# A change to a kernel

A Trainium2 kernel in Tile for eight cores. Each change is traced through the code before it is run; then its result is given, and at the end why.

## The inputs

From the reference program:

~~~python
kernel_name = 'mk_seq_postln_d1_jaxref_r4_711e97'
~~~

The reference program's inputs, by name, type and shape, before any split over the cores:

~~~text
L0_attn_x: bfloat16 [2, 2048, 256]
L0_attn_Wq: bfloat16 [256, 512]
L0_attn_Wk: bfloat16 [256, 512]
L0_attn_Wv: bfloat16 [256, 256]
L0_attn_Wo: bfloat16 [256, 256]
L0_attn_lambda_q1: bfloat16 [16]
L0_attn_lambda_k1: bfloat16 [16]
L0_attn_lambda_q2: bfloat16 [16]
L0_attn_lambda_k2: bfloat16 [16]
L0_attn_gamma: bfloat16 [256]
L0_attn_beta: bfloat16 [256]
L0_ffn_rn_g: bfloat16 [256]
L0_ffn_rn_b: bfloat16 [256]
L0_ffn_router_w: bfloat16 [8, 256]
L0_ffn_router_b: bfloat16 [8]
L0_ffn_ln_g: bfloat16 [8, 256]
L0_ffn_ln_b: bfloat16 [8, 256]
L0_ffn_w1: bfloat16 [8, 256, 1024]
L0_ffn_b1: bfloat16 [8, 1024]
L0_ffn_w2: bfloat16 [8, 1024, 256]
L0_ffn_b2: bfloat16 [8, 256]
~~~

## The kernel

This version passes the check below.

~~~python
import math
import numpy as np
import concourse.bass as bass
import concourse.tile as tile
from concourse import mybir
F32 = mybir.dt.float32
BF = mybir.dt.bfloat16
I32 = mybir.dt.int32
U32 = mybir.dt.uint32
ALU = mybir.AluOpType
ACT = mybir.ActivationFunctionType
AX = mybir.AxisListType
PSUM = bass.MemoryType.PSUM
N_CORES = 8
B, S, D, H, E, I = 2, 2048, 256, 16, 8, 1024
HD = 16
QN = 512
NB = 4
KT = 16
CH = 3
EPS = 1e-5
LAMBDA_INIT = 0.8 - 0.6 * math.exp(-0.3 * 11)
def input_shard_spec():
    return {"L0_attn_x": ("core_a", None, None)}
def kernel(tc: tile.TileContext, ins: dict, outs: list) -> None:
    nc = tc.nc
    x = ins["L0_attn_x"]
    out = outs[0]
    g = {k.replace("L0_attn_", "").replace("L0_ffn_", ""): v for k, v in ins.items()}
    mask_np = np.zeros((128, 2), np.float32)
    for p in range(128):
        mask_np[p, (p // 16) % 2] = 1.0
    mask_d = nc.inline_tensor(mask_np, name="mask_c")
    sel_np = np.zeros((E, E, 128), np.float32)
    for e in range(E):
        sel_np[e, e, :] = 1.0 / 256.0
    sel_d = nc.inline_tensor(sel_np, name="sel_c")
    ind_np = np.zeros((128, 8), np.float32)
    for p in range(128):
        ind_np[p, p // 16] = 1.0
    ind_d = nc.inline_tensor(ind_np, name="ind_c")
    iota_d = nc.inline_tensor(np.tile(np.arange(8, dtype=np.float32), (128, 1)), name="iota_c")
    from contextlib import ExitStack
    with ExitStack() as st:
        cp = st.enter_context(tc.tile_pool(name="const", bufs=1))
        wp = st.enter_context(tc.tile_pool(name="work", bufs=2))
        pp = st.enter_context(tc.tile_pool(name="probs", bufs=4))
        psb = st.enter_context(tc.tile_pool(name="psb", bufs=1, space=PSUM))
        psm = st.enter_context(tc.tile_pool(name="psm", bufs=2, space=PSUM))
        early = ExitStack()
        ep = early.enter_context(tc.tile_pool(name="early", bufs=1))
        ew = early.enter_context(tc.tile_pool(name="earlyw", bufs=4))
        sp = early.enter_context(tc.tile_pool(name="slowp", bufs=2))
        bigc = [0]
        pcc = [0]
        BANK = 2048
        def big(nm):
            o = bigc[0] % 2 * CH
            bigc[0] += 1
            return psb.tile([128, CH * 512], F32, name=nm, tag=f"big{o}", offset=o * BANK)
        def small(nm, nb):
            o = bigc[0] % 2 * CH
            bigc[0] += 1
            return psb.tile([128, nb * 512], F32, name=nm, tag=f"sm{o}", offset=o * BANK)
        def piece():
            pcc[0] += 1
            if pcc[0] % 2 and pcc[0] < 27:
                return psb.tile([128, 512], F32, name="pc", tag="pc2", offset=2 * BANK)[:]
            return misc([128, 512], F32, "pcm")[:]
        def misc(shape, dt=F32, nm="misc"):
            return psm.tile(shape, dt, name=nm, tag="misc")
        def acct():
            return psm.tile([128, 512], F32, name="acc", tag="misc")
        def load_w(nm, cols, eng, pool):
            t = pool.tile([128, 2, cols], BF, name="w_" + nm)
            eng.dma_start(out=t[:], in_=g[nm][:, :].rearrange("(k p) c -> p k c", p=128))
            return t
        wk = load_w("Wk", 512, nc.scalar, ep)
        mask = cp.tile([128, 2], F32, name="mask")
        nc.scalar.dma_start(out=mask[:], in_=mask_d[:, :])
        wz = cp.tile([128, 512], BF, name="wz")
        nc.vector.memset(wz[:], 0.5)
        pid = nc.sync.partition_id()
        xg = []
        for j in range(4):
            t = ep.tile([128, 4, D], BF, name=f"xg{j}")
            off = ((pid + j) % 4) * 512
            nc.sync.dma_start(out=t[:], in_=x[0, bass.ds(off, 512), :].rearrange("(t p) d -> p t d", p=128))
            xg.append(t)
            if j == 0:
                wq = load_w("Wq", 512, nc.sync, ep)
                wv = load_w("Wv", 256, nc.sync, ep)
        identf = cp.tile([128, 128], F32, name="identf")
        nc.gpsimd.memset(identf[:], 0.0)
        nc.gpsimd.affine_select(out=identf[:], in_=identf[:], pattern=[[-1, 128]], compare_op=ALU.not_equal, fill=1.0, base=0, channel_multiplier=1)
        ident = cp.tile([128, 128], BF, name="ident")
        nc.vector.tensor_copy(out=ident[:], in_=identf[:])
        V = [cp.tile([128, 4, H, 32], BF, name=f"v{j}") for j in range(4)]
        for j in range(4):
            nc.gpsimd.memset(V[j][:], 0.0)
            nc.gpsimd.memset(V[j][:, :, :, HD:HD + 1], 1.0)
        ones = cp.tile([128, 128], BF, name="ones")
        nc.gpsimd.memset(ones[:], 1.0)
        nhalf = cp.tile([128, 2], F32, name="nhalf")
        nc.gpsimd.memset(nhalf[:], -0.5)
        econ = cp.tile([128, 1], F32, name="econ")
        nc.gpsimd.memset(econ[:], math.e)
        lam_in = cp.tile([128, 4, HD], BF, name="lam_in")
        for i, nm in enumerate(["lambda_q1", "lambda_k1", "lambda_q2", "lambda_k2"]):
            nc.sync.dma_start(out=lam_in[:, i, :], in_=g[nm][None, :].broadcast_to([128, HD]))
        ind = cp.tile([128, 8], BF, name="ind")
        nc.gpsimd.dma_start(out=ind[:], in_=ind_d[:, :])
        bet = cp.tile([128, D], BF, name="bet")
        nc.sync.dma_start(out=bet[:], in_=g["beta"][None, :].broadcast_to([128, D]))
        prm = cp.tile([32, D], BF, name="prm")
        nc.gpsimd.memset(prm[:], 0.0)
        nc.sync.dma_start(out=prm[0:8, :], in_=g["ln_g"][:, :])
        nc.sync.dma_start(out=prm[8:16, :], in_=g["ln_b"][:, :])
        nc.sync.dma_start(out=prm[16:24, :], in_=g["router_w"][:, :])
        nc.sync.dma_start(out=prm[24:25, :], in_=g["rn_g"][None, :])
        nc.sync.dma_start(out=prm[25:26, :], in_=g["rn_b"][None, :])
        gam = cp.tile([128, D], BF, name="gam")
        nc.sync.dma_start(out=gam[:], in_=g["gamma"][None, :].broadcast_to([128, D]))
        rb = cp.tile([128, E], BF, name="rb")
        nc.sync.dma_start(out=rb[:], in_=g["router_b"][None, :].broadcast_to([128, E]))
        wo = load_w("Wo", 256, nc.sync, cp)
        iota = cp.tile([128, 8], F32, name="iota")
        nc.sync.dma_start(out=iota[:], in_=iota_d[:, :])
        b1 = cp.tile([E, I], BF, name="b1")
        nc.sync.dma_start(out=b1[:], in_=g["b1"][:, :])
        sel = cp.tile([E, E, 128], BF, name="sel")
        nc.gpsimd.dma_start(out=sel[:], in_=sel_d[:, :, :])
        b2 = cp.tile([E, D], BF, name="b2")
        nc.sync.dma_start(out=b2[:], in_=g["b2"][:, :])
        w1 = []
        w2 = []
        for e in range(E):
            t = cp.tile([128, 2, I], BF, name=f"w1_{e}")
            nc.sync.dma_start(out=t[:], in_=g["w1"][e].rearrange("(k p) c -> p k c", p=128))
            w1.append(t)
        for e in range(E):
            t = cp.tile([128, 8, D], BF, name=f"w2_{e}")
            nc.sync.dma_start(out=t[:], in_=g["w2"][e].rearrange("(i p) d -> p i d", p=128))
            w2.append(t)
        xT = [ep.tile([128, 2, 512], BF, name=f"xT{j}") for j in range(4)]
        xb = cp.tile([128, NB, D], F32, name="xb")
        KTt = [[cp.tile([128, 512], BF, name=f"kt{m}_{j}") for j in range(4)] for m in range(4)]
        QZ = [cp.tile([128, 2, QN], BF, name=f"qz{m}") for m in range(4)]
        def transpose_x(j, split=False):
            ps = misc([128, 2, 512], BF, "xt_ps")
            for t in range(4):
                for k in range(2):
                    nc.tensor.transpose(ps[:, k, t * 128:(t + 1) * 128], xg[j][:, t, k * 128:(k + 1) * 128], ident[:])
            nc.vector.tensor_copy(out=xT[j][:], in_=ps[:])
        def q_mm(ps, m, c0, c1):
            for k in range(2):
                nc.tensor.matmul(ps, lhsT=wq[:, k, m * 128:(m + 1) * 128], rhs=xT[0][:, k, c0:c1], start=(k == 0), stop=(k == 1))
        def q_proj(m, c0, c1, ps):
            q_mm(ps, m, c0, c1)
            for s in range(2):
                nc.vector.tensor_scalar(out=QZ[m][:, s, c0:c1], in0=ps, scalar1=mask[:, s:s + 1], scalar2=None, op0=ALU.mult)
        def k_proj(ps, m, j, eng=None):
            for k in range(2):
                nc.tensor.matmul(ps, lhsT=wk[:, k, m * 128:(m + 1) * 128], rhs=xT[j][:, k, :], start=(k == 0), stop=(k == 1))
            if eng is None:
                nc.vector.tensor_copy(out=KTt[m][j][:], in_=ps)
            else:
                nc.scalar.copy(out=KTt[m][j][:], in_=ps)
        def v_proj(ps, j, h, act=False):
            for t in range(2):
                for k in range(2):
                    nc.tensor.matmul(ps[:, t * 256:(t + 1) * 256], lhsT=xT[j][:, k, (2 * h + t) * 128:(2 * h + t + 1) * 128], rhs=wv[:, k, :],
                                     start=(k == 0 and t == 0), stop=(k == 1), skip_group_check=True)
            dst = V[j][:, 2 * h:2 * h + 2, :, 0:HD]
            src = ps.rearrange("p (t h d) -> p t h d", t=2, h=H)
            if act:
                nc.scalar.copy(out=dst, in_=src)
            else:
                nc.vector.tensor_copy(out=dst, in_=src)
        ET = mybir.EngineType
        st.enter_context(tc.manual_schedule(engines={ET.PE, ET.Activation, ET.DVE}))
        def warm(ps, n):
            for _ in range(n):
                nc.tensor.matmul(ps, lhsT=wz[:, 0:128], rhs=wz[:], start=True, stop=True, skip_group_check=True)
        wps = acct()
        warm(wps[:], 9)
        transpose_x(0)
        k_proj(big("k0_ps")[:, 0:512], 0, 0, eng="act")
        q_proj(0, 0, 256, wps[:, 0:256])
        nlam = cp.tile([128, 1], F32, name="nlam")
        def lam_fn():
            prod = wp.tile([128, 2, HD], F32, name="lprod")
            lsum = wp.tile([128, 2], F32, name="lsum")
            lv = lam_in[:].rearrange("p (a b) d -> p a b d", a=2)
            nc.vector.tensor_tensor(out=prod[:], in0=lv[:, :, 0, :], in1=lv[:, :, 1, :], op=ALU.mult)
            nc.vector.tensor_reduce(out=lsum[:], in_=prod[:], axis=AX.X, op=ALU.add)
            nc.scalar.activation(out=lsum[:], in_=lsum[:], func=ACT.Exp)
            nc.vector.tensor_tensor(out=nlam[:], in0=lsum[:, 1:2], in1=lsum[:, 0:1], op=ALU.subtract)
            nc.vector.tensor_scalar(out=nlam[:], in0=nlam[:], scalar1=-LAMBDA_INIT, scalar2=None, op0=ALU.add)
        prmT = cp.tile([128, 2, 32], F32, name="prmT")
        dgb = cp.tile([128, 2, E], F32, name="dgb")
        rwT = cp.tile([128, 2, E], F32, name="rwT")
        rbias = cp.tile([128, E], F32, name="rbias")
        hold = {}
        def prep_params():
            ps = misc([128, 2, 32], BF, "prm_ps")
            for k in range(2):
                nc.tensor.transpose(ps[:, k, :], prm[:, k * 128:(k + 1) * 128], ident[0:32, 0:32])
            nc.vector.tensor_copy(out=prmT[:], in_=ps[:])
            nc.vector.tensor_tensor(out=dgb[:], in0=prmT[:, :, 8:16], in1=prmT[:, :, 0:8], op=ALU.subtract)
            nc.vector.tensor_scalar(out=dgb[:], in0=dgb[:], scalar1=1.0 / 256.0, scalar2=None, op0=ALU.mult)
            for k in range(2):
                nc.vector.tensor_scalar(out=rwT[:, k, :], in0=prmT[:, k, 16:24], scalar1=prmT[:, k, 24:25], scalar2=None, op0=ALU.mult)
            for k in range(2):
                bb = wp.tile([128, 128], F32, name="rnb_b")
                nc.vector.tensor_scalar(out=bb[:], in0=ones[:], scalar1=prmT[:, k, 25:26], scalar2=None, op0=ALU.mult)
                hold["rnb", k] = bb
        def prep_params2():
            ps = misc([128, E], F32, "rb_ps")
            for k in range(2):
                nc.tensor.matmul(ps[:], lhsT=hold["rnb", k][:], rhs=prmT[:, k, 16:24], start=(k == 0), stop=(k == 1))
            nc.vector.tensor_tensor(out=rbias[:], in0=ps[:], in1=rb[:], op=ALU.add)
            for b in range(NB):
                nc.gpsimd.tensor_tensor(out=xb[:, b, :], in0=xg[0][:, b, :], in1=bet[:], op=ALU.add)
        def prep_w1a(e):
            for k in range(2):
                bb = wp.tile([128, 128], BF, name=f"dgb_b{k}")
                nc.vector.tensor_scalar(out=bb[:], in0=ones[:], scalar1=dgb[:, k, e:e + 1], scalar2=None, op0=ALU.mult)
                hold["dgb", e, k] = bb
        def prep_w1(e, h):
            ps = misc([128, 512], F32, "beta_ps")
            for k in range(2):
                bb = hold["dgb", e, k]
                nc.tensor.matmul(ps[:], lhsT=bb[:], rhs=w1[e][:, k, h * 512:(h + 1) * 512], start=(k == 0), stop=False)
            nc.tensor.matmul(ps[:], lhsT=sel[:, e, :], rhs=b1[:, h * 512:(h + 1) * 512], start=False, stop=True)
            for k in range(2):
                sl = w1[e][:, k, h * 512:(h + 1) * 512]
                nc.vector.scalar_tensor_tensor(out=sl, in0=sl, scalar=prmT[:, k, e:e + 1], in1=ps[:], op0=ALU.mult, op1=ALU.add)
        def rsqrt(v, n):
            y = wp.tile([128, n], F32, name=f"rs_o{n}")
            nc.gpsimd.tensor_tensor(out=y[:], in0=v, in1=nhalf[:, 0:n], op=ALU.pow)
            return y[:]
        def stats(src):
            s6 = wp.tile([128, 6], F32, name="bn6")
            mv = wp.tile([128, 2], F32, name="bn2")
            nc.vector.bn_stats(out=s6[:], in_=src)
            nc.vector.bn_aggr(out=mv[:], in_=s6[:])
            return mv
        asb = [cp.tile([128, D], BF, name=f"asb{b}") for b in range(NB)]
        def fin_a(b, m, acc):
            asv = wp.tile([128, 256], F32, name="asv")
            nc.vector.tensor_copy(out=asv[:], in_=acc[:, 0:256])
            hold["asv", b, m] = asv
        def fin_b(b, m):
            asv = hold.pop(("asv", b, m))
            ps = misc([128, 2, 128], F32, "den_ps")
            for s in range(2):
                nc.tensor.transpose(ps[:, s, :], asv[:, s * 128:(s + 1) * 128], identf[:])
            av4 = ps[:].rearrange("p s (h d) -> p s h d", d=32)
            rec = wp.tile([128, 2, 4], F32, name="rec")
            nc.vector.reciprocal(out=rec[:], in_=av4[:, :, :, HD])
            nc.vector.tensor_scalar(out=rec[:, 1, :], in0=rec[:, 1, :], scalar1=nlam[:, 0:1], scalar2=None, op0=ALU.mult)
            tmp = wp.tile([128, 2, 4, HD], F32, name="atmp")
            nc.vector.tensor_tensor(out=tmp[:], in0=av4[:, :, :, 0:HD], in1=rec[:].unsqueeze(3).broadcast_to([128, 2, 4, HD]), op=ALU.mult)
            nc.vector.tensor_tensor(out=asb[b][:, m * 64:(m + 1) * 64].rearrange("p (a d) -> p a d", a=4), in0=tmp[:, 0], in1=tmp[:, 1], op=ALU.add)
            if b > 1:
                nc.vector.copy_predicated(out=asb[b][:, m * 64:(m + 1) * 64], mask=flag[:].broadcast_to([128, 64]), data=aslow[b][:, m * 64:(m + 1) * 64])
        GROUPS = [(0, 1), (2,), (3,)]
        GOF = {0: (0, 0), 1: (0, 1), 2: (1, 0), 3: (2, 0)}
        xnT = [cp.tile([128, 2, 128 * len(gr)], BF, name=f"xnT{i}") for i, gr in enumerate(GROUPS)]
        comb = [cp.tile([128, E], F32, name=f"comb{b}") for b in range(NB)]
        yac = [cp.tile([128, D], F32, name=f"yac{b}") for b in range(NB)]
        yout = [cp.tile([128, D], BF, name=f"yout{b}") for b in range(NB)]
        aslow = [cp.tile([128, D], BF, name=f"aslow{b}") for b in range(NB)]
        for b in range(NB):
            nc.gpsimd.memset(aslow[b][:], 0.0)
        red = cp.tile([8, 4, 8], F32, name="red")
        flag = cp.tile([128, 1], I32, name="flag")
        LIM = (4.0 * 60.0) ** 2
        def g_sq(m, j):
            srcs = [KTt[m][j][:]] if j < 4 else [QZ[m][:, s, :] for s in range(2)]
            for i, src in enumerate(srcs):
                sq = ew.tile([128, 512], BF, name="ksq")
                nc.gpsimd.tensor_tensor(out=sq[:], in0=src, in1=src, op=ALU.mult)
                hold["sq", m, j, i] = sq
        def g_sq2(m, j):
            ps = misc([8, 512], F32, "sq_ps")
            n = 1 if j < 4 else 2
            for i in range(n):
                nc.tensor.matmul(ps[:], lhsT=ind[:], rhs=hold["sq", m, j, i][:], start=(i == 0), stop=(i == n - 1))
            nc.vector.tensor_reduce(out=red[:, m, j:j + 1], in_=ps[:], axis=AX.X, op=ALU.max)
        def g_flag():
            bd = wp.tile([8, 4], F32, name="g_bd")
            nc.vector.tensor_reduce(out=bd[:], in_=red[:, :, 0:4], axis=AX.X, op=ALU.max)
            nc.vector.tensor_tensor(out=bd[:], in0=bd[:], in1=red[:, :, 4], op=ALU.mult)
            nc.vector.tensor_scalar(out=bd[:], in0=bd[:], scalar1=LIM, scalar2=None, op0=ALU.is_le)
            ok = wp.tile([8, 1], F32, name="g_ok")
            nc.vector.tensor_reduce(out=ok[:], in_=bd[:], axis=AX.X, op=ALU.min)
            nc.vector.tensor_scalar(out=ok[:], in0=ok[:], scalar1=-1.0, scalar2=1.0, op0=ALU.mult, op1=ALU.add)
            un = wp.tile([8, 128], BF, name="g_un")
            nc.vector.tensor_scalar(out=un[:], in0=ones[0:8, :], scalar1=ok[:, 0:1], scalar2=None, op0=ALU.mult)
            ps = misc([128, 1], F32, "fl_ps")
            nc.tensor.matmul(ps[:], lhsT=un[:], rhs=ones[0:8, 0:1], start=True, stop=True)
            nc.vector.tensor_copy(out=flag[:], in_=ps[:])
        def slow_head(ps, pt, b, m, hh, s, t0):
            rows = slice(32 * hh, 32 * hh + 32)
            h = m * 4 + hh
            qs = QZ[m][rows, s, b * 128:(b + 1) * 128]
            mx = sp.tile([128, 4], F32, name="sl_mx")
            for j in range(4):
                nc.tensor.matmul(ps[:, 0:512], lhsT=qs, rhs=KTt[m][j][rows, :], start=True, stop=True)
                nc.vector.tensor_reduce(out=mx[:, j:j + 1], in_=ps[:, 0:512], axis=AX.X, op=ALU.max)
            nm = sp.tile([128, 1], F32, name="sl_nm")
            nc.vector.tensor_reduce(out=nm[:], in_=mx[:], axis=AX.X, op=ALU.max)
            nc.vector.tensor_scalar(out=nm[:], in0=nm[:], scalar1=-0.25, scalar2=None, op0=ALU.mult)
            o = ps[:, 1024:1024 + 32]
            for j in range(4):
                nc.tensor.matmul(ps[:, 0:512], lhsT=qs, rhs=KTt[m][j][rows, :], start=True, stop=True)
                p = sp.tile([128, 512], BF, name="sl_p")
                nc.scalar.activation(out=p[:], in_=ps[:, 0:512], func=ACT.Exp, scale=0.25, bias=nm[:, 0:1])
                for t in range(4):
                    nc.tensor.transpose(pt[:, t * 128:(t + 1) * 128], p[:, t * 128:(t + 1) * 128], ident[:])
                pT = sp.tile([128, 512], BF, name="sl_pT")
                nc.vector.tensor_copy(out=pT[:], in_=pt[:])
                for t in range(4):
                    nc.tensor.matmul(o, lhsT=pT[:, t * 128:(t + 1) * 128], rhs=V[j][:, t, h, :], start=(j == 0 and t == 0), stop=(j == 3 and t == 3))
            r = sp.tile([128, 1], F32, name="sl_r")
            nc.vector.reciprocal(out=r[:], in_=ps[:, 1024 + HD:1024 + HD + 1])
            if s == 0:
                nc.vector.tensor_scalar(out=t0[:], in0=ps[:, 1024:1024 + HD], scalar1=r[:, 0:1], scalar2=None, op0=ALU.mult)
            else:
                nc.vector.tensor_scalar(out=r[:], in0=r[:], scalar1=nlam[:, 0:1], scalar2=None, op0=ALU.mult)
                nc.vector.scalar_tensor_tensor(out=aslow[b][:, h * HD:(h + 1) * HD], in0=ps[:, 1024:1024 + HD], scalar=r[:, 0:1], in1=t0[:],
                                               op0=ALU.mult, op1=ALU.add)
        def g_if():
            fv = nc.values_load(flag[0:1, 0:1], engines=[ET.PE, ET.Activation, ET.DVE])
            ps = big("sl_ps")
            pt = misc([128, 512], BF, "sl_pt")
            with tc.If(fv > 0, preferred_fallthrough_block=False):
                for b in range(NB):
                    for m in range(4):
                        for hh in range(4):
                            t0 = sp.tile([128, HD], F32, name="sl_t0")
                            for s in range(2):
                                slow_head(ps, pt, b, m, hh, s, t0)
        T = {}
        def p0(b):
            if b <= 1:
                nc.vector.copy_predicated(out=asb[b][:], mask=flag[:].broadcast_to([128, D]), data=aslow[b][:])
            ps = misc([128, 2, 128], BF, "at_ps")
            for k in range(2):
                nc.tensor.transpose(ps[:, k, :], asb[b][:, k * 128:(k + 1) * 128], ident[:])
            aT = wp.tile([128, 2, 128], BF, name="aT")
            nc.vector.tensor_copy(out=aT[:], in_=ps[:])
            T[b] = [aT]
        def p1(b):
            aT, = T[b]
            ps = misc([128, D], F32, "wo_ps")
            for k in range(2):
                nc.tensor.matmul(ps[:], lhsT=aT[:, k, :], rhs=wo[:, k, :], start=(k == 0), stop=(k == 1))
            mv = stats(ps[:])
            ve = wp.tile([128, 1], F32, name="ve")
            nc.vector.tensor_scalar(out=ve[:], in0=mv[:, 1:2], scalar1=EPS, scalar2=None, op0=ALU.add)
            r = rsqrt(ve[:], 1)
            t = wp.tile([128, D], F32, name="ln_t")
            nc.vector.scalar_tensor_tensor(out=t[:], in0=ps[:], scalar=mv[:, 0:1], in1=gam[:], op0=ALU.subtract, op1=ALU.mult)
            y = wp.tile([128, D], F32, name="ln_y")
            nc.vector.scalar_tensor_tensor(out=y[:], in0=t[:], scalar=r, in1=xb[:, b, :], op0=ALU.mult, op1=ALU.add)
            mv = stats(y[:])
            vv = wp.tile([128, 2], F32, name="vv")
            nc.vector.tensor_scalar(out=vv[:, 0:1], in0=mv[:, 1:2], scalar1=1.0 + EPS, scalar2=EPS * EPS, op0=ALU.mult, op1=ALU.add)
            nc.vector.tensor_scalar(out=vv[:, 1:2], in0=mv[:, 1:2], scalar1=EPS, scalar2=None, op0=ALU.add)
            r = rsqrt(vv[:], 2)
            xn = wp.tile([128, D], F32, name="xn")
            nc.vector.tensor_scalar(out=xn[:], in0=y[:], scalar1=mv[:, 0:1], scalar2=r[:, 0:1], op0=ALU.subtract, op1=ALU.mult)
            hid = wp.tile([128, D], F32, name="hid")
            nc.gpsimd.tensor_scalar(out=hid[:], in0=y[:], scalar1=mv[:, 0:1], scalar2=r[:, 1:2], op0=ALU.subtract, op1=ALU.mult)
            T[b] = [xn, hid]
        def p2(b):
            xn, hid = T[b]
            gi, go = GOF[b]
            ps = misc([128, 2, 128], F32, "xn_ps")
            for k in range(2):
                nc.tensor.transpose(ps[:, k, :], xn[:, k * 128:(k + 1) * 128], identf[:])
            nc.vector.tensor_scalar(out=xnT[gi][:, :, go * 128:(go + 1) * 128], in0=ps[:], scalar1=1.0, scalar2=None, op0=ALU.add)
            xnf = wp.tile([128, 2, 128], F32, name="xnf")
            nc.vector.tensor_copy(out=xnf[:], in_=ps[:])
            T[b] = [xnf, hid]
        def p3(b):
            xnf, hid = T[b]
            ps = misc([128, E], F32, "lg_ps")
            for k in range(2):
                nc.tensor.matmul(ps[:], lhsT=xnf[:, k, :], rhs=rwT[:, k, :], start=(k == 0), stop=(k == 1))
            lg = wp.tile([128, E], F32, name="lg")
            nc.vector.tensor_tensor(out=lg[:], in0=ps[:], in1=rbias[:], op=ALU.add)
            mx = wp.tile([128, 8], F32, name="mx")
            nc.vector.max(out=mx[:], in_=lg[:])
            ww = wp.tile([128, 2], F32, name="ww")
            nc.vector.tensor_tensor(out=ww[:, 1:2], in0=mx[:, 1:2], in1=mx[:, 0:1], op=ALU.subtract)
            nc.gpsimd.tensor_tensor(out=ww[:, 1:2], in0=econ[:], in1=ww[:, 1:2], op=ALU.pow)
            ix = wp.tile([128, 8], U32, name="ix")
            nc.vector.max_index(out=ix[:], in_max=mx[:], in_values=lg[:])
            ixf = wp.tile([128, 8], F32, name="ixf")
            nc.vector.tensor_copy(out=ixf[:], in_=ix[:])
            T[b] = [hid, ww, ixf]
        def p4(b):
            hid, ww, ixf = T[b]
            nc.vector.tensor_scalar(out=ww[:, 0:1], in0=ww[:, 1:2], scalar1=1.0, scalar2=None, op0=ALU.add)
            nc.vector.reciprocal(out=ww[:, 0:1], in_=ww[:, 0:1])
            nc.vector.tensor_tensor(out=ww[:, 1:2], in0=ww[:, 1:2], in1=ww[:, 0:1], op=ALU.mult)
            c2 = wp.tile([128, 8], F32, name="c2")
            nc.vector.tensor_scalar(out=comb[b][:], in0=iota[:], scalar1=ixf[:, 0:1], scalar2=ww[:, 0:1], op0=ALU.is_equal, op1=ALU.mult)
            nc.vector.tensor_scalar(out=c2[:], in0=iota[:], scalar1=ixf[:, 1:2], scalar2=ww[:, 1:2], op0=ALU.is_equal, op1=ALU.mult)
            nc.vector.tensor_tensor(out=comb[b][:], in0=comb[b][:], in1=c2[:], op=ALU.add)
            cb = wp.tile([128, E], BF, name="cb")
            nc.vector.tensor_copy(out=cb[:], in_=comb[b][:])
            T[b] = [hid, cb]
        def p5(b):
            hid, cb = T[b]
            ps = misc([E, 128], BF, "ct_ps")
            nc.tensor.transpose(ps[:], cb[:], ident[:])
            cT = wp.tile([E, 128], BF, name="cT")
            nc.vector.tensor_copy(out=cT[:], in_=ps[:])
            T[b] = [hid, cT]
        def p6(b):
            hid, cT = T[b]
            ps = misc([128, D], F32, "b2_ps")
            nc.tensor.matmul(ps[:], lhsT=cT[:], rhs=b2[:], start=True, stop=True)
            nc.vector.tensor_tensor(out=yac[b][:], in0=ps[:], in1=hid[:], op=ALU.add)
        POST = [(p0, 0), (p1, 0), (p2, 4), (p3, 5), (p4, 6), (p5, 7), (p6, 7)]
        hg = {}
        def g1(gi, c0):
            w = 128 * len(GROUPS[gi])
            per = CH * 512 // w
            pb = 512 // w
            c1 = min(64, c0 + per)
            if gi == 0 and c0 == 0:
                early.close()
                hg["pool"] = st.enter_context(tc.tile_pool(name="hgp", bufs=1))
                hg[0] = hg["pool"].tile([128, 64, 256], BF, name="hG", tag="hG")
            if gi == 1 and c0 == 0:
                hg[1] = hg[2] = hg["pool"].tile([128, 64, 256], BF, name="hG2", tag="hG")
            G = hg[gi][:, :, 0:256] if gi == 0 else hg[gi][:].rearrange("p c (u t) -> p (c u) t", u=2)[:, (gi - 1) * 64:gi * 64, :]
            ps = big("g1_ps")
            for c in range(c0, c1):
                e, i = divmod(c, 8)
                for k in range(2):
                    nc.tensor.matmul(ps[:, (c - c0) * w:(c - c0 + 1) * w], lhsT=w1[e][:, k, i * 128:(i + 1) * 128],
                                     rhs=xnT[gi][:, k, :], start=(k == 0 and (c - c0) % pb == 0), stop=(k == 1), skip_group_check=True)
            nc.scalar.activation(out=G[:, c0:c1, :].rearrange("p c t -> p (c t)"), in_=ps[:, 0:(c1 - c0) * w], func=ACT.Gelu)
            return c1
        def g1_all(gi):
            c = 0
            while c < 64:
                c = g1(gi, c)
        g2ps = {}
        def g2(b, e, half, alt=False):
            gi, go = GOF[b]
            G = hg[gi]
            if half == 0:
                g2ps[b, e] = acct()[:, 0:D] if alt else misc([128, D], F32, "g2_ps")[:]
            ps = g2ps[b, e]
            for i in range(4 * half, 4 * half + 4):
                c = e * 8 + i
                lh = G[:, c, go * 128:(go + 1) * 128] if gi == 0 else G[:].rearrange("p c (u t) -> p (c u) t", u=2)[:, (gi - 1) * 64 + c, :]
                nc.tensor.matmul(ps, lhsT=lh, rhs=w2[e][:, i, :], start=(i == 0), stop=(i == 7))
            if half == 1:
                nc.vector.scalar_tensor_tensor(out=yac[b][:], in0=ps, scalar=comb[b][:, e:e + 1], in1=yac[b][:], op0=ALU.mult, op1=ALU.add)
        from concourse.kernels.custom_comms.mesh import tile_mesh_allgather_device
        of = out[:, :, :].rearrange("n s d -> (n s) d").rearrange("(r b p) d -> p r b d", p=128, b=NB)
        def final(b):
            mv = stats(yac[b][:])
            ve = wp.tile([128, 1], F32, name="ve2")
            nc.vector.tensor_scalar(out=ve[:], in0=mv[:, 1:2], scalar1=EPS, scalar2=None, op0=ALU.add)
            r = rsqrt(ve[:], 1)
            nc.vector.tensor_scalar(out=yout[b][:], in0=yac[b][:], scalar1=mv[:, 0:1], scalar2=r, op0=ALU.subtract, op1=ALU.mult)
            ev = cp.tile([128, N_CORES, D], BF, name="every", tag="every")
            tile_mesh_allgather_device(tc, ev[:], yout[b][:], "R p f -> S p R f", replica_groups=[list(range(N_CORES))])
            nc.sync.dma_start(out=of[:, :, b, :], in_=ev[:])
        banks = [(b, 0, kp, hh) for kp in range(KT // 2) for b in range(2) for hh in range(4)]
        banks += [(b, m, kp, hh) for b in range(NB) for m in range(4) if m > 0 or b > 1 for kp in range(KT // 2) for hh in range(4)]
        NST = 68
        chunks = [banks[i:i + 2] for i in range(0, NST, 2)] + [banks[i:i + CH] for i in range(NST, len(banks), CH)]
        accs = {}
        def qk(ci):
            st2 = ci * 2 < NST
            ps = small("s_ps", 2) if st2 else big("s_ps")
            for r in range(2):
                for j, (b, m, kp, hh) in enumerate(chunks[ci]):
                    kt = 2 * kp + r
                    rows = slice(32 * hh, 32 * hh + 32)
                    nc.tensor.matmul(ps[:, j * 512 + r * 256:j * 512 + r * 256 + 256],
                                     lhsT=KTt[m][kt // 4][rows, (kt % 4) * 128:(kt % 4 + 1) * 128],
                                     rhs=QZ[m][rows, :, b * 128:(b + 1) * 128], start=True, stop=True, skip_group_check=True)
            return ps
        def exp(ci, ps):
            n = len(chunks[ci]) * 512
            p = pp.tile([128, CH * 512], BF, name="p_sb")
            nc.scalar.activation(out=p[:, 0:n], in_=ps[:, 0:n], func=ACT.Exp, scale=0.25)
            return p
        def av(ci, p):
            segs = []
            for j, (b, m, kp, hh) in enumerate(chunks[ci]):
                if not segs or segs[-1][0][1:3] != (b, m):
                    segs.append([])
                segs[-1].append((j, b, m, kp, hh))
            for seg in segs:
                av_seg(ci, p, seg)
        def av_seg(ci, p, seg):
            for r in range(2):
                for j, b, m, kp, hh in seg:
                    if (b, m) not in accs:
                        accs[(b, m)] = psb.tile([128, 512], F32, name="accx", tag="accx", offset=5 * BANK) if (b, m) == (1, 0) else acct()
                    kt = 2 * kp + r
                    o = j * 512 + r * 256
                    nc.tensor.matmul(accs[(b, m)][32 * hh:32 * hh + 32, 0:256], lhsT=V[kt // 4][:, kt % 4, m * 4 + hh, :],
                                     rhs=p[:, o:o + 256], start=(kt == 0), stop=(kt == KT - 1), skip_group_check=True)
            for j, b, m, kp, hh in seg:
                if kp == KT // 2 - 1 and hh == 3:
                    fin_a(b, m, accs[(b, m)])
                    at(ci + 2, fin_b, b, m)
        work = {}
        def at(ci, fn, *a):
            work.setdefault(ci, []).append((fn, a))
        def k_late(m, j):
            k_proj(piece(), m, j)
        def q_late(m):
            q_proj(m, 0, 512, piece())
        def q_rest():
            q_proj(0, 256, 512, piece()[:, 0:256])
        def v_late(j, h):
            v_proj(piece(), j, h)
        n0 = NST // 2
        used = set()
        def cof(bank):
            return bank // 2 if bank < NST else n0 + (bank - NST) // CH
        def lastc(b, m):
            return cof(max(i for i, k in enumerate(banks) if k[:2] == (b, m)))
        def job(t, *fns):
            while t in used:
                t += 1
            used.add(t)
            for f in fns:
                at(t, *f)
            return t
        for b in range(NB):
            for m in range(4):
                used.add(lastc(b, m) + 1)
                used.add(lastc(b, m) + 2)
        plan = [(0, v_late, 0, 0), (1, transpose_x, 1), (2, v_late, 0, 1), (3, k_late, 0, 1), (4, q_late, 1), (5, transpose_x, 2),
                (6, v_late, 1, 0), (7, k_late, 1, 0), (8, v_late, 1, 1), (9, k_late, 0, 2), (10, k_late, 1, 1), (11, transpose_x, 3),
                (12, k_late, 1, 2), (13, v_late, 2, 0), (14, lam_fn), (15, v_late, 2, 1), (16, k_late, 0, 3), (17, k_late, 1, 3), (18, q_rest),
                (19, v_late, 3, 0), (20, q_late, 2), (21, k_late, 2, 0), (22, v_late, 3, 1), (23, k_late, 2, 1), (24, k_late, 2, 2),
                (25, k_late, 2, 3), (26, q_late, 3), (27, k_late, 3, 0), (28, k_late, 3, 1), (29, k_late, 3, 2), (30, k_late, 3, 3)]
        for pl in plan:
            at(pl[0], *pl[1:])
        t = 33
        t = job(t + 1, (prep_params,))
        t = job(t + 1, (prep_params2,))
        for i in range(20):
            t = job(t + 1, (g_sq2, i // 5, i % 5))
            at(t - 3, g_sq, i // 5, i % 5)
        t = job(t + 2, (g_flag,))
        at(t + 2, g_if)
        def post(b, t):
            t = job(t, (p0, b))
            t = job(t + 1, (p1, b))
            t = job(t + 4, (p2, b))
            t2 = job(t + 1, (p3, b))
            at(t2 + 1, p4, b)
            t3 = job(t2 + 2, (p5, b))
            t3 = job(t3 + 1, (p6, b))
            return t, t3
        fin = [lastc(b, 3) + 3 for b in range(NB)]
        post(0, max(t + 3, fin[0]))
        tw = t + 3
        for e in range(E):
            at(tw, prep_w1a, e)
            for h in range(2):
                tw = job(tw + 1, (prep_w1, e, h))
        g1t, t = post(1, fin[1])
        g1t = max(g1t, tw) + 1
        pre = {g1t: [(g1_all, (0,))]}
        t = max(t, g1t) + 1
        for e in range(E):
            for bb in range(2):
                t = job(t, (g2, bb, e, 0), (g2, bb, e, 1)) + 2
        at(t, final, 0)
        at(t + 2, final, 1)
        post(2, fin[2])
        n = len(chunks)
        pend = []
        s_ps = qk(0)
        for ci in range(n):
            p = exp(ci, s_ps)
            pend.append((ci, p))
            if ci in pre:
                av(*pend.pop(0))
                for fn, a in pre[ci]:
                    fn(*a)
            if ci + 1 < n:
                s_ps = qk(ci + 1)
            if len(pend) > 1:
                av(*pend.pop(0))
            if ci in work:
                for fn, a in work.pop(ci):
                    fn(*a)
        L = NB - 1
        c = g1(1, 0)
        for pr in pend:
            av(*pr)
        c = g1(1, c)
        while work:
            for fn, a in work.pop(min(work)):
                fn(*a)
        p0(L)
        c = g1(1, c)
        p1(L)
        while c < 64:
            c = g1(1, c)
        g2(2, 0, 0, alt=True)
        g2(2, 0, 1)
        g2(2, 1, 0)
        g2(2, 1, 1)
        p2(L)
        c = g1(2, 0)
        p3(L)
        p4(L)
        c = g1(2, c)
        g2(2, 2, 0, alt=True)
        g2(2, 2, 1)
        p5(L)
        g2(2, 3, 0, alt=True)
        g2(2, 3, 1)
        p6(L)
        jobs = [(2, e) for e in range(4, E)] + [(L, e) for e in range(E)]
        i = 0
        while jobs or c < 64:
            if c < 64:
                c = g1(2, c)
            for _ in range(2):
                if jobs and (jobs[0][0] == 2 or jobs[0][1] * 8 + 8 <= c - 12 or c == 64):
                    b, e = jobs.pop(0)
                    g2(b, e, 0, alt=i % 2 == 1)
                    g2(b, e, 1)
                    i += 1
                    if (b, e) == (2, E - 1):
                        final(2)
        final(L)
~~~

## The check

Each version is built for the chip and then run in the instruction-level simulator with its race detector on. The run must end, and the outputs must be finite and agree with the reference within bounds. A version can fail by a data race, a semaphore race, a deadlock, NaN or inf, wrong values, a read of memory that it has not written, or a refusal by the build. The simulator fills memory that was never written with NaN and refuses most reads of bytes that still belong to an earlier tile. Tile gives a tile its slot at its first write; tiles of one tag take their slots in the order in which the code first writes them, while other ready work may be reordered; a deadlock over slots is found when the kernel is built. The race detector takes semaphore waits and drains, with what follows from them, as order. Queue order serves between TensorE's matmuls and transposes, except in the row-tile case below; on another engine it does not order a compute instruction's write after an earlier compute instruction's read, whatever the distance. It also counts as data races, when nothing orders them, two engines on one PSUM bank and 32-partition quadrant, reads included; two matmuls from different row tiles of one tiling mode into one bank and quadrant; and two Pool instructions in which different Q7 cores both read or both write the same 16 partitions, the cores being counted from each operand's start partition. A wait on an engine's compute instruction covers its earlier compute instructions. Most reads of SBUF or PSUM bytes last written under another tensor's name are refused, padding included.

## Change 1, to the kernel above

~~~diff
--- before.py
+++ after.py
@@ -63,11 +63,13 @@
             bigc[0] += 1
             return psb.tile([128, nb * 512], F32, name=nm, tag=f"sm{o}", offset=o * BANK)
         def piece():
-            pcc[0] += 1
-            if pcc[0] % 2 and pcc[0] < 27:
-                return psb.tile([128, 512], F32, name="pc", tag="pc2", offset=2 * BANK)[:]
             return misc([128, 512], F32, "pcm")[:]
+        inb = []
         def misc(shape, dt=F32, nm="misc"):
+            if inb:
+                n = int(np.prod(shape[1:]))
+                t = inb[0][0][0:shape[0], 512:512 + n] if dt == F32 else inb[0][1][0:shape[0], 0:n]
+                return t.rearrange("p (a b) -> p a b", a=shape[1]) if len(shape) == 3 else t
             return psm.tile(shape, dt, name=nm, tag="misc")
         def acct():
             return psm.tile([128, 512], F32, name="acc", tag="misc")
@@ -179,14 +181,17 @@
                 nc.vector.tensor_copy(out=dst, in_=src)
         ET = mybir.EngineType
         st.enter_context(tc.manual_schedule(engines={ET.PE, ET.Activation, ET.DVE}))
-        def warm(ps, n):
+        def warm(ps, w, n=1):
             for _ in range(n):
-                nc.tensor.matmul(ps, lhsT=wz[:, 0:128], rhs=wz[:], start=True, stop=True, skip_group_check=True)
+                nc.tensor.matmul(ps, lhsT=wz[:, 0:128], rhs=wz[:, 0:w], start=True, stop=True, skip_group_check=True)
         wps = acct()
-        warm(wps[:], 9)
+        dps = psb.tile([128, 512], F32, name="dps", tag="accx", offset=5 * BANK)
+        warm(dps[:], 512, 10)
         transpose_x(0)
+        warm(dps[:], 512, 3)
         k_proj(big("k0_ps")[:, 0:512], 0, 0, eng="act")
         q_proj(0, 0, 256, wps[:, 0:256])
+        warm(dps[:], 512, 4)
         nlam = cp.tile([128, 1], F32, name="nlam")
         def lam_fn():
             prod = wp.tile([128, 2, HD], F32, name="lprod")
@@ -247,15 +252,16 @@
             nc.vector.bn_aggr(out=mv[:], in_=s6[:])
             return mv
         asb = [cp.tile([128, D], BF, name=f"asb{b}") for b in range(NB)]
-        def fin_a(b, m, acc):
-            asv = wp.tile([128, 256], F32, name="asv")
-            nc.vector.tensor_copy(out=asv[:], in_=acc[:, 0:256])
+        def fin_a(b, m, acc, n):
+            asv = wp.tile([128, 512], F32, name="asv")
+            nc.vector.tensor_copy(out=asv[:, 0:n], in_=acc[:, 0:n])
             hold["asv", b, m] = asv
-        def fin_b(b, m):
-            asv = hold.pop(("asv", b, m))
+        def fin_b(b, m, nb):
+            asv = hold["asv", 0 if nb == 2 else b, m]
             ps = misc([128, 2, 128], F32, "den_ps")
             for s in range(2):
-                nc.tensor.transpose(ps[:, s, :], asv[:, s * 128:(s + 1) * 128], identf[:])
+                o = s * 256 + b * 128 if nb == 2 else s * 128
+                nc.tensor.transpose(ps[:, s, :], asv[:, o:o + 128], identf[:])
             av4 = ps[:].rearrange("p s (h d) -> p s h d", d=32)
             rec = wp.tile([128, 2, 4], F32, name="rec")
             nc.vector.reciprocal(out=rec[:], in_=av4[:, :, :, HD])
@@ -333,20 +339,25 @@
                 nc.vector.scalar_tensor_tensor(out=aslow[b][:, h * HD:(h + 1) * HD], in0=ps[:, 1024:1024 + HD], scalar=r[:, 0:1], in1=t0[:],
                                                op0=ALU.mult, op1=ALU.add)
         def g_if():
-            fv = nc.values_load(flag[0:1, 0:1], engines=[ET.PE, ET.Activation, ET.DVE])
+            fv = nc.values_load(flag[0:1, 0:1], engines=[ET.PE, ET.Activation, ET.DVE, ET.Pool])
             ps = big("sl_ps")
             pt = misc([128, 512], BF, "sl_pt")
-            with tc.If(fv > 0, preferred_fallthrough_block=False):
+            with tc.If(fv > 0):
                 for b in range(NB):
                     for m in range(4):
                         for hh in range(4):
                             t0 = sp.tile([128, HD], F32, name="sl_t0")
                             for s in range(2):
                                 slow_head(ps, pt, b, m, hh, s, t0)
+                inb.append((ps, pt))
+                for b in range(2):
+                    for fn in (p0, p1, p2, p3, p4, p5, p6):
+                        fn(b)
+                inb.clear()
         T = {}
         def p0(b):
-            if b <= 1:
-                nc.vector.copy_predicated(out=asb[b][:], mask=flag[:].broadcast_to([128, D]), data=aslow[b][:])
+            if inb:
+                nc.vector.tensor_copy(out=asb[b][:], in_=aslow[b][:])
             ps = misc([128, 2, 128], BF, "at_ps")
             for k in range(2):
                 nc.tensor.transpose(ps[:, k, :], asb[b][:, k * 128:(k + 1) * 128], ident[:])
@@ -477,21 +488,29 @@
             ev = cp.tile([128, N_CORES, D], BF, name="every", tag="every")
             tile_mesh_allgather_device(tc, ev[:], yout[b][:], "R p f -> S p R f", replica_groups=[list(range(N_CORES))])
             nc.sync.dma_start(out=of[:, :, b, :], in_=ev[:])
-        banks = [(b, 0, kp, hh) for kp in range(KT // 2) for b in range(2) for hh in range(4)]
-        banks += [(b, m, kp, hh) for b in range(NB) for m in range(4) if m > 0 or b > 1 for kp in range(KT // 2) for hh in range(4)]
-        NST = 68
-        chunks = [banks[i:i + 2] for i in range(0, NST, 2)] + [banks[i:i + CH] for i in range(NST, len(banks), CH)]
+        banks = [("p", 0, m, kt, hh) for m in range(4) for kt in range(KT) for hh in range(4)]
+        banks += [("s", b, m, kp, hh) for b in range(2, NB) for m in range(4) for kp in range(KT // 2) for hh in range(4)]
+        chunks = [banks[i:i + CH] for i in range(0, len(banks), CH)]
+        lastc = {}
+        for i, k in enumerate(banks):
+            lastc[k[1:3]] = i // CH
         accs = {}
         def qk(ci):
-            st2 = ci * 2 < NST
-            ps = small("s_ps", 2) if st2 else big("s_ps")
+            ps = big("s_ps")
+            need = 704 - heavy.get(ci - 1, 0)
+            while need > 0:
+                warm(ps[:, 0:min(need, 512)], min(need, 512))
+                need -= 512
             for r in range(2):
-                for j, (b, m, kp, hh) in enumerate(chunks[ci]):
-                    kt = 2 * kp + r
+                for j, (kind, b, m, k, hh) in enumerate(chunks[ci]):
+                    if kind == "p" and r:
+                        continue
+                    n = 512 if kind == "p" else 256
+                    kt = k if kind == "p" else 2 * k + r
                     rows = slice(32 * hh, 32 * hh + 32)
-                    nc.tensor.matmul(ps[:, j * 512 + r * 256:j * 512 + r * 256 + 256],
+                    nc.tensor.matmul(ps[:, j * 512 + r * 256:j * 512 + r * 256 + n],
                                      lhsT=KTt[m][kt // 4][rows, (kt % 4) * 128:(kt % 4 + 1) * 128],
-                                     rhs=QZ[m][rows, :, b * 128:(b + 1) * 128], start=True, stop=True, skip_group_check=True)
+                                     rhs=QZ[m][rows, :, b * 128:b * 128 + n // 2], start=True, stop=True, skip_group_check=True)
             return ps
         def exp(ci, ps):
             n = len(chunks[ci]) * 512
@@ -500,28 +519,39 @@
             return p
         def av(ci, p):
             segs = []
-            for j, (b, m, kp, hh) in enumerate(chunks[ci]):
-                if not segs or segs[-1][0][1:3] != (b, m):
+            for j, (kind, b, m, k, hh) in enumerate(chunks[ci]):
+                if not segs or segs[-1][0][2:4] != (b, m):
                     segs.append([])
-                segs[-1].append((j, b, m, kp, hh))
+                segs[-1].append((j, kind, b, m, k, hh))
             for seg in segs:
                 av_seg(ci, p, seg)
         def av_seg(ci, p, seg):
             for r in range(2):
-                for j, b, m, kp, hh in seg:
+                for j, kind, b, m, k, hh in seg:
+                    if kind == "p" and r:
+                        continue
                     if (b, m) not in accs:
-                        accs[(b, m)] = psb.tile([128, 512], F32, name="accx", tag="accx", offset=5 * BANK) if (b, m) == (1, 0) else acct()
-                    kt = 2 * kp + r
+                        accs[(b, m)] = acct()
+                    n = 512 if kind == "p" else 256
+                    kt = k if kind == "p" else 2 * k + r
                     o = j * 512 + r * 256
-                    nc.tensor.matmul(accs[(b, m)][32 * hh:32 * hh + 32, 0:256], lhsT=V[kt // 4][:, kt % 4, m * 4 + hh, :],
-                                     rhs=p[:, o:o + 256], start=(kt == 0), stop=(kt == KT - 1), skip_group_check=True)
-            for j, b, m, kp, hh in seg:
-                if kp == KT // 2 - 1 and hh == 3:
-                    fin_a(b, m, accs[(b, m)])
-                    at(ci + 2, fin_b, b, m)
+                    nc.tensor.matmul(accs[(b, m)][32 * hh:32 * hh + 32, 0:n], lhsT=V[kt // 4][:, kt % 4, m * 4 + hh, :],
+                                     rhs=p[:, o:o + n], start=(kt == 0), stop=(kt == KT - 1), skip_group_check=True)
+            for j, kind, b, m, k, hh in seg:
+                if hh == 3 and k == (KT if kind == "p" else KT // 2) - 1:
+                    if kind == "p":
+                        fin_a(b, m, accs[(b, m)], 512)
+                        at(ci + 2, fin_b, 0, m, 2)
+                        at(ci + 3, fin_b, 1, m, 2)
+                    else:
+                        fin_a(b, m, accs[(b, m)], 256)
+                        at(ci + 2, fin_b, b, m, 1)
         work = {}
+        heavy = {}
+        COLS = {"prep_w1": 1024, "g_sq2": 512, "g2": 1024, "v_late": 1024, "k_late": 1024, "q_late": 1024, "q_rest": 512, "transpose_x": 1024}
         def at(ci, fn, *a):
             work.setdefault(ci, []).append((fn, a))
+            heavy[ci] = heavy.get(ci, 0) + COLS.get(fn.__name__, 0)
         def k_late(m, j):
             k_proj(piece(), m, j)
         def q_late(m):
@@ -530,38 +560,39 @@
             q_proj(0, 256, 512, piece()[:, 0:256])
         def v_late(j, h):
             v_proj(piece(), j, h)
-        n0 = NST // 2
         used = set()
-        def cof(bank):
-            return bank // 2 if bank < NST else n0 + (bank - NST) // CH
-        def lastc(b, m):
-            return cof(max(i for i, k in enumerate(banks) if k[:2] == (b, m)))
         def job(t, *fns):
+            t = int(t)
             while t in used:
                 t += 1
             used.add(t)
             for f in fns:
                 at(t, *f)
             return t
-        for b in range(NB):
-            for m in range(4):
-                used.add(lastc(b, m) + 1)
-                used.add(lastc(b, m) + 2)
-        plan = [(0, v_late, 0, 0), (1, transpose_x, 1), (2, v_late, 0, 1), (3, k_late, 0, 1), (4, q_late, 1), (5, transpose_x, 2),
-                (6, v_late, 1, 0), (7, k_late, 1, 0), (8, v_late, 1, 1), (9, k_late, 0, 2), (10, k_late, 1, 1), (11, transpose_x, 3),
-                (12, k_late, 1, 2), (13, v_late, 2, 0), (14, lam_fn), (15, v_late, 2, 1), (16, k_late, 0, 3), (17, k_late, 1, 3), (18, q_rest),
-                (19, v_late, 3, 0), (20, q_late, 2), (21, k_late, 2, 0), (22, v_late, 3, 1), (23, k_late, 2, 1), (24, k_late, 2, 2),
-                (25, k_late, 2, 3), (26, q_late, 3), (27, k_late, 3, 0), (28, k_late, 3, 1), (29, k_late, 3, 2), (30, k_late, 3, 3)]
-        for pl in plan:
-            at(pl[0], *pl[1:])
-        t = 33
-        t = job(t + 1, (prep_params,))
-        t = job(t + 1, (prep_params2,))
+        for (b, m), f in lastc.items():
+            used.update((f + 1, f + 2, f + 3) if b == 0 else (f + 1, f + 2))
+        plan = [(v_late, 0, 0), (transpose_x, 1), (v_late, 0, 1), (k_late, 0, 1), (transpose_x, 2), (v_late, 1, 0), (k_late, 0, 2), (v_late, 1, 1),
+                (transpose_x, 3), (v_late, 2, 0), (k_late, 0, 3), (v_late, 2, 1), (q_late, 1), (v_late, 3, 0), (v_late, 3, 1), (k_late, 1, 0),
+                (k_late, 1, 1), (k_late, 1, 2), (k_late, 1, 3)]
+        for t, pl in enumerate(plan):
+            job(t, pl)
+        at(15, lam_fn)
+        tf = 23.0
+        later = [(q_late, 2)] + [(k_late, 2, j) for j in range(4)] + [(q_late, 3)] + [(k_late, 3, j) for j in range(4)] + [(q_rest,), (prep_params,), None, (prep_params2,)]
+        for pl in later:
+            if pl is not None:
+                tf = max(tf, job(tf, pl))
+            tf += 1.6
+        for e in range(E):
+            at(int(tf) - 1, prep_w1a, e)
+            for h in range(2):
+                tf = max(tf, job(tf, (prep_w1, e, h))) + 1.5
+        fin = {b: lastc[(0 if b < 2 else b, 3)] + 4 for b in range(NB)}
         for i in range(20):
-            t = job(t + 1, (g_sq2, i // 5, i % 5))
+            t = job(tf, (g_sq2, i // 5, i % 5))
+            tf = max(tf, t) + 1.2
             at(t - 3, g_sq, i // 5, i % 5)
-        t = job(t + 2, (g_flag,))
-        at(t + 2, g_if)
+        tg = job(t + 1, (g_flag,))
         def post(b, t):
             t = job(t, (p0, b))
             t = job(t + 1, (p1, b))
@@ -571,23 +602,18 @@
             t3 = job(t2 + 2, (p5, b))
             t3 = job(t3 + 1, (p6, b))
             return t, t3
-        fin = [lastc(b, 3) + 3 for b in range(NB)]
-        post(0, max(t + 3, fin[0]))
-        tw = t + 3
-        for e in range(E):
-            at(tw, prep_w1a, e)
-            for h in range(2):
-                tw = job(tw + 1, (prep_w1, e, h))
-        g1t, t = post(1, fin[1])
-        g1t = max(g1t, tw) + 1
-        pre = {g1t: [(g1_all, (0,))]}
-        t = max(t, g1t) + 1
+        ta, tb = post(0, fin[0])
+        ga, gb = post(1, fin[1] + 2)
+        g1t = max(ga, tb, gb, tg) + 2
+        pre = {g1t: [(g_if, ()), (g1_all, (0,))]}
+        t = g1t + 1
         for e in range(E):
             for bb in range(2):
                 t = job(t, (g2, bb, e, 0), (g2, bb, e, 1)) + 2
         at(t, final, 0)
         at(t + 2, final, 1)
         post(2, fin[2])
+        print("sched", fin, tg, g1t, t, len(chunks))
         n = len(chunks)
         pend = []
         s_ps = qk(0)
~~~

### Trace

1. Hunks in order.
- `piece()` always returns a `misc` tile (tag "misc", 2 slots). `misc` returns views of `sl_ps`/`sl_pt` while `inb` is non-empty.
- `warm` takes a width. New `dps` has tag "accx" at bank 5. `wps` is first written by `q_proj`.
- `fin_a`/`fin_b` get widths: `asv` is 512 fp32 wide, and one pair serves b=0,1.
- `g_if` adds Pool and runs p0..p6 for b=0,1 inside the If. `p0` copies `aslow` only there.
- `banks` now holds 256 pair entries and 256 single ones. `lastc` becomes a dict. `qk` adds warm matmuls from `heavy`.
- `av_seg` takes kinds, and the accx accumulator goes.
- The plan, job times, `tg`, `g1t` and `pre` change, and `g_if` moves to `g1t`.

2. Start-up PSUM. `big` is 3 banks, at 0-2 or 3-5. `dps` is bank 5. `k0_ps` takes banks 0-2 (bigc=0), and the first `s_ps` takes banks 3-5 (bigc=1). Does `dps` overlap a live tile? Its last write, `warm(dps[:], 512, 4)`, precedes `qk(0)`, nothing reads it, and both writers are TensorE, where MATMULs complete in program order. `xt_ps` takes a misc slot first and `wps` the second. Closed.

3. Warm matmuls in `qk`. With heavy=0, need=704: widths 512, then 192, both into `ps[:, 0:...]`, bank 0 of the tile. The real matmul then writes 512 columns with `start=True`. The zero region is the whole bank, and the data is overwritten. With heavy=1024 no warm runs. For pairs each bank gets one row tile (one hh). For singles both r halves of a bank use the same hh. No two 32-row tiles meet in one bank within a chunk. Closed.

4. Pair layout. rhs `QZ[m][rows, :, 0:256]` gives columns s*256+q. `fin_b` reads `o = s*256 + b*128`, so b=1, s=1 reads 384:512. That matches. Singles use `b*128:b*128+128`, with o = s*128. The key `0 if nb == 2 else b` matches `fin_a(b=0)`. Closed.

5. Chunks: 512 banks / 3 = 171 chunks. Last chunks are:
- (0,m): 63//3=21, 127//3=42, 191//3=63, 255//3=85
- (2,m): 287//3=95, 319//3=106, 351//3=117, 383//3=127
- (3,3): 170

Chunk 21 holds bank 63 (m=0) and banks 64, 65 (m=1). Two segments run, with `fin_a` before the next `acct()`, so misc has a slot. Closed.

6. Early producers. In iteration ci, `qk(ci+1)` and `av(ci-1)` come before `work[ci]`. The plan fills slots 0..18.
- K tile 1 (bank 16, chunk 5, issued in iteration 4): `k_late(0,1)` in slot 3.
- K tile 2 (chunk 10, iteration 9): slot 6. K tile 3 (chunk 16, iteration 15): slot 10.
- V[0] second half (chunk 2, av in iteration 3): slot 2. V[1] (chunk 5, iteration 6): slot 5. V[2] (iteration 11): slot 9. V[3] (iteration 17): slot 13.
- m=1 (chunk 21, iteration 20): q in slot 12, k0 in slot 15.

All are written before the first read. Closed.

7. Later jobs. `used` holds 22,23,24, 43,44,45, 64,65,66, 86,87,88, 96,97, ... With tf=23.0, `q_late(2)` lands at 25. Steps of 1.6 give k2 at 26, 28, 29, 31; `q_late(3)` about 33; k3 at 34, 36, 37, 39; `q_rest` about 41; `prep_params` 42; `prep_params2` 46, tf=47.6. m=2 is needed in iteration 41, m=3 in iteration 63 and `q_rest` by iteration 76, for `g_sq(0, 4)`. All in time.

8. `prep_w1` from 47.6 in steps of 1.5: 47, 49, 50, 52, 53, 55, 56, 58, 59, 61, 62, then 64-66 are used, so 67; 68, 70, 71, 73; tf=74.5. `prep_w1a(e)` at int(tf)-1 precedes its users. Its tags have two slots, and at most e and e+1 are live. At 49 the list runs `prep_w1(0,1)`, then `prep_w1a(1)`. Closed.

9. `g_sq2` from 74.5 in steps of 1.2: i=0..9 at 74, 75, 76, 78, 79, 80, 81, 82, 84, 85. For i=10, 86-88 are used, so 89, tf=90.2. Then 90, 91, 92, 93, about 95; i=16 finds 96, 97 used and takes 98; then 99, 100, 101. `tg = job(t + 1, (g_flag,))` gives 102. Even without any collision the last is at 74.5+19*1.2=97.3 or later, so `tg` is at least 98. `ksq` has four slots, and the live count peaks at 4. Closed on slots.

10. Who reads `flag`, and when? `p0` no longer does. `fin_b` keeps, outside the diff, `if b > 1:` with `nc.vector.copy_predicated(..., mask=flag[:].broadcast_to([128, 64]), data=aslow[b]...)`. `fin_a(2,0)` fires in av(95), and `at(ci + 2, fin_b, b, m, 1)` puts `fin_b(2,0)` in `work[97]`. Is `flag` written by then? Its only writer is `nc.vector.tensor_copy(out=flag[:], in_=ps[:])` in `g_flag`, in `work[102]`. `flag` comes from `cp.tile` with no memset; only `aslow` is memset. Could the scheduler put the write first? Both are on VectorE under `manual_schedule`, where code order holds, and a read traced before a write is not made to depend on it. The mask is therefore read from bytes nobody has written.

11. Was this order sound before? The old `g_flag` and `g_if` were jobs well before b=2 finished, since b=2 came in the last half of the banks and the jobs ran consecutively from 34. The move past 97 is new.

12. `g_if` at `g1t`. post(0) starts from 89 and post(1) after it, so `g1t` exceeds 104, also after `fin_b(2,0)`. Even with a written flag, `aslow[2]` columns 0:64 would be zeros when the slow path is taken. That needs flag=1, so it is only conditional. `early.close()` follows `g_if` in the same `pre` list, so `sp` is still open. Closed.

13. `inb` views: `sl_ps` 512:768 for `[128,2,128]` F32, and `sl_pt` 0:256 for BF; both lie inside their tiles. SBUF growth is 2 slots x 1 KiB for `asv`, against roughly 203,000 of about 212,800 bytes in the printed pools; the allgather's own is not shown.

14. Weighing. The unwritten `flag` read in `work[97]` occurs on every schedule and for every input, before the write in `work[102]`. The stale `aslow[2]` matters only if the flag is set. Forecast: the run is stopped at `copy_predicated` in `fin_b(2, 0)` for reading never-written memory.

Verdict before the run: it reads memory that it has not written, or goes out of bounds (chance of passing: 4 in 100).

### Result

The version read memory that it had not written, or went out of bounds.

~~~text
concourse.bass_interp.WorkerFailure: Worker process crashed during simulation: 1 (exit code 1), 2 (exit code 1), 3 (exit code 1), 4 (exit code 1), 5 (exit code 1), 6 (exit code 1), 7 (exit code 1), 8 (exit code 1)
Worker 1 raised RuntimeError: Attempt to read data for sbuf tensor flag_322 (id: 105) accessed memory that's uninitialized
(The other workers' errors are in this exception's `raised`, and on stderr.)
~~~

## Trying a fix

Step 10 found it: `flag_322` is `flag`, read by `copy_predicated` in `fin_b(2, 0)` in iteration 97, before its write in 102. Merging must also follow `g_if`, iteration 119, for step 12's stale `aslow`; `p0(2)`, iteration 131, and `p0(3)` do.

~~~diff
--- before.py
+++ after.py
@@ -270,6 +270,4 @@
             nc.vector.tensor_tensor(out=tmp[:], in0=av4[:, :, :, 0:HD], in1=rec[:].unsqueeze(3).broadcast_to([128, 2, 4, HD]), op=ALU.mult)
             nc.vector.tensor_tensor(out=asb[b][:, m * 64:(m + 1) * 64].rearrange("p (a d) -> p a d", a=4), in0=tmp[:, 0], in1=tmp[:, 1], op=ALU.add)
-            if b > 1:
-                nc.vector.copy_predicated(out=asb[b][:, m * 64:(m + 1) * 64], mask=flag[:].broadcast_to([128, 64]), data=aslow[b][:, m * 64:(m + 1) * 64])
         GROUPS = [(0, 1), (2,), (3,)]
         GOF = {0: (0, 0), 1: (0, 1), 2: (1, 0), 3: (2, 0)}
@@ -359,4 +357,6 @@
             if inb:
                 nc.vector.tensor_copy(out=asb[b][:], in_=aslow[b][:])
+            elif b > 1:
+                nc.vector.copy_predicated(out=asb[b][:], mask=flag[:].broadcast_to([128, D]), data=aslow[b][:])
             ps = misc([128, 2, 128], BF, "at_ps")
             for k in range(2):
~~~

Every remaining read of `flag` follows its write in iteration 102, and both late merges follow the `If`, so `aslow` is complete on either path. The patch adds no tile, and `asb[2]` and `asb[3]` have no reader before `p0`. What remains is code that the stopped run never reached: the `If` with Pool, its views of `sl_ps` and `sl_pt`, the reuse of early memory and the gathers. Passing is likelier than not. Chance of passing: 72 in 100.

The patched version passed the check.

The run confirms that the mask is no longer read before its write and that the code after iteration 97 passes as far as the check's inputs take it, though the version was not run on a chip. The patch cures the fault: both late merges follow `g_flag` and `g_if`. It gives up the copies spread over `fin_b`. For b=3 that was not needed, since `fin_b(3, 0)` runs in iteration 140; its copy now waits for `p0(L)`.

## Why change 1 failed

The rule comes from the check and the message: `copy_predicated` may not read bytes that nothing has written, even when they serve only as a mask. `flag` has no memset, so the order of the code has to put `g_flag` first. In the older kernel it did: that job ran long before b=2 finished its first accumulator.

A chip would be exposed too (not run). By the code, leftover nonzero bytes in `flag` would copy the zeros of `aslow[2]` over columns 0:64 of `asb[2]`.

The trace in hindsight. The forecast was right. Step 10 decided it, resting on the counts of steps 5 and 9, which recount exactly, as do the slots of steps 6 to 8. The result settles that the read is met before the write. Step 12's second fault, the stale `aslow[2]` on the slow path, was real by the code, and it covered columns 64:128 as well: `fin_b(2, 1)` in 108 also precedes `g_if` at 119. The patched version does not have it, since `p0(2)` copies after `g_if`. Whether the check's inputs ever set the flag is not shown, so the pass alone does not prove the slow path. Step 13 left the allgather's own space open; the patched version builds with the same tiles.

To carry over. When a change delays the job that computes a flag, work out the iteration of its write and of every remaining reader, including predicated copies outside the diff that another accumulator's end schedules. Check the data behind the mask against the same times.
